# Two cross-attention layers with layer norm, Fourier mixing and ternary projection

A Trainium2 kernel in raw Bass, and a series of changes to it. Each change is traced through the code, then its result is given.

The kernel first runs a setup block, which scales each tensor named in `SPLITS` by its absolute maximum and splits it into two fp16 parts. The list `SPLITS` fixes the order of these splits: the vector engine finds the maximum, GpSimd reduces it over the partitions, the scalar engine writes the high part and the vector engine writes the low part, with `absmax_ready`, `scale_ready`, `hi_done` and `lo_done` counting the steps. The tensor engine multiplies from the two places of `w_hl` into `kbank` and `vbank`, and SP stores the split keys and values to DRAM. A second block then walks over the eight batch items in a pipeline of the stages "W", "X", "Y" and "Z". Inside a block, order between engines comes from explicit semaphore counts such as `bank_full`, `bank_free` and `prep`.

## The inputs

The reference program's inputs, by name, type and shape:

~~~text
x: float32 [8, 512, 512]
ctx_1024: float32 [8, 77, 512]
mask_BxS2_ik0: int32 [8, 77]
L0_xattn_q_w: float32 [512, 512]
L0_xattn_q_b: float32 [512]
L0_xattn_k_w: float32 [512, 512]
L0_xattn_k_b: float32 [512]
L0_xattn_v_w: float32 [512, 512]
L0_xattn_v_b: float32 [512]
L0_ffn_packed_weight: int32 [65536]
L0_ffn_weight_scale: float32 [1]
L0_ffn_bias: float32 [512]
L1_xattn_Wq: float32 [512, 16, 64]
L1_xattn_bq: float32 [16, 64]
L1_xattn_Wk: float32 [512, 16, 64]
L1_xattn_bk: float32 [16, 64]
L1_xattn_Wv: float32 [512, 16, 64]
L1_xattn_bv: float32 [16, 64]
L1_xattn_Wo: float32 [16, 64, 512]
L1_xattn_bo: float32 [512]
L1_ffn_w_freq_real: float32 [512, 512]
L1_ffn_w_freq_imag: float32 [512, 512]
L1_ffn_bias: float32 [512]
~~~

## The kernel

This version passes the check below. Parts that the changes do not touch are left out, as marked.

~~~python
import numpy as np
import concourse.bass as bass
from concourse import mybir
from contextlib import ExitStack
F32 = mybir.dt.float32
F16 = mybir.dt.float16
BF16 = mybir.dt.bfloat16
I32 = mybir.dt.int32
ALU = mybir.AluOpType
ACT = mybir.ActivationFunctionType
AX = mybir.AxisListType
P = 128
B, S, D = 8, 512, 512
KEYS = 77
ROWS = B * KEYS
NT = S // P
ND = D // P
H0, H1 = 32, 64
D1 = 16 * H1
ND1 = D1 // P
G = 4
GK = 4 * KEYS
CH = (GK + 2) // 3
GKP = 3 * CH
RC = (ROWS + P - 1) // P
RL = ROWS - (RC - 1) * P
EPS = 1e-5
MAGIC = 12582912.0
PS = 256.0
BIG = -1e30
# ... lines 31 to 36 left out
A_USES = [[("Y", "t", 0)], [("Z", "out", 0), ("Y", "t", 1)], [("Y", "t", 2)], [("Z", "out", 1), ("Y", "t", 3)],
          [("X", "pv", 0)], [("Z", "out", 2)], [("X", "pv", 1)], [("Z", "out", 3)],
          [("Y", "q", 0), ("X", "pv", 2)], [("Y", "q", 1)]]
M_USES = [("X", "pv", 3), ("Y", "q", 2), ("X", "t", 0), ("Y", "q", 3), ("X", "t", 1), ("Y", "q", 4)]
B_USES = [[("Y", "q", 5), ("X", "t", 2)], [("Y", "q", 6), ("X", "t", 3)], [("Y", "q", 7), ("X", "f", 0), ("X", "f", 1)],
# ... lines 42 to 45 left out
C_USES = [("Y", "pv", 4), ("W", "q", 1), ("Y", "pv", 5), ("W", "q", 2), ("Y", "pv", 6), ("W", "q", 3), ("Y", "pv", 7)]
BANK_ORDER = sum(A_USES, []) + M_USES + sum(B_USES, []) + C_USES
AFTER_W = len(BANK_ORDER) - 1 - BANK_ORDER.index(("W", "q", 3))
HI_ORDER = [u for u in BANK_ORDER if u[:2] in (("Y", "t"), ("Y", "q"), ("Z", "t"), ("W", "t"), ("W", "q"), ("Y", "pv"))]
STAGES = "XYZW"
PER = {s: sum(u[0] == s for u in BANK_ORDER) for s in STAGES}
PER_HI = {s: sum(u[0] == s for u in HI_ORDER) for s in STAGES}
class Iteration:
    def __init__(self, i, present):
        self.i, self.present = i, present
        lag = {"W": -1, "X": 0, "Y": 1, "Z": 2}
# ... lines 57 to 67 left out
    def bank(self, *use):
        k = self.order.index(use)
        return k % 2, self.total(PER) + k
# ... lines 71 to 90 left out
def program(nc, x, ctxT, mask, wq0, bq0, wk0, bk0, wv0, bv0, packed, wscale, bf0,
            wq1, bq1, wk1, bk1, wv1, bv1, wo, bo, wf, bf1, dft, eye, out):
    scr_k0 = nc.dram_tensor("scr_k0", (P, B, 2 * ND * KEYS), F16, kind="Internal").ap()
    scr_k1 = nc.dram_tensor("scr_k1", (P, B, 2 * ND1 * KEYS), F16, kind="Internal").ap()
    scr_v0 = nc.dram_tensor("scr_v0", (RC * P, 4, 2 * G * H0), F16, kind="Internal").ap()
    scr_v1 = nc.dram_tensor("scr_v1", (RC * P, 4, 2 * G * H1), F16, kind="Internal").ap()
    keep = ExitStack()
    with keep:
        def sb(stack, name, shape, dt):
            return stack.enter_context(nc.sbuf_tensor(name, shape, dt))
# ... lines 101 to 131 left out
    a = allmax[:, slot:slot + 1]
    step(dve.tensor_scalar(a, a, 1e-30, 1e37, ALU.max, ALU.min))
    step(dve.tensor_scalar(a.bitcast(I32), a.bitcast(I32), 0x7F800000, None, ALU.bitwise_and))
    step(dve.reciprocal(k["scale"][:, slot:slot + 1], a))
    step(dve.tensor_scalar(k["scale"][:, slot:slot + 1], k["scale"][:, slot:slot + 1], 32.0, None, ALU.mult))
    step(dve.tensor_scalar(k["inv"][:, slot:slot + 1], a, 1.0 / 32.0, None, ALU.mult))
SPLITS = [("WF", 2), ("WQ0", 1), ("CTX", 1), ("WQ1", 2), ("WK0", 1), ("WO", 2), ("M", 1), ("WV0", 1), ("WK1A", 1), ("K0", 1),
          ("WV1A", 1), ("V0", 1), ("WV1B", 1), ("WK1B", 1), ("V1", 2), ("K1", 2)]
NTH = {name: n for n, (name, _) in enumerate(SPLITS)}
def split_count(name, parts=None):
    n = NTH[name]
    return sum(p for _, p in SPLITS[:n]) + (SPLITS[n][1] if parts is None else parts)
def setup(nc, k, ctxT, wk0, bk0, wv0, bv0, wk1, bk1, wv1, bv1, scr_k0, scr_k1, scr_v0, scr_v1,
          mask, wq0, bq0, packed, wscale, bf0, wq1, bq1, wo, bo, wf, bf1, dft, eye):
    here = ExitStack()
    with here:
        def sb(name, shape, dt):
            return here.enter_context(nc.sbuf_tensor(name, shape, dt))
        def sem(name):
            return here.enter_context(nc.semaphore(name))
# ... lines 152 to 175 left out
        kbank = here.enter_context(nc.psum_tensor("a_kbank", [P, 4, D], F32))
        vbank = here.enter_context(nc.psum_tensor("a_vbank", [P, 4, D], F32))
# ... lines 178 to 182 left out
        f_full, f_hi, f_free = sem("a_f_full"), sem("a_f_hi"), sem("a_f_free")
        tern_rows, tern_full, tern_done = sem("a_tern_rows"), sem("a_tern_full"), sem("a_tern_done")
        kout, vout, kfac_ready, part_max = sem("a_kout"), sem("a_vout"), sem("a_kfac_ready"), sem("a_part_max")
        K0N, K1N = 2 * ND, 2 * ND1
        F1, F2 = 2 * ND, 3 * ND
        STAGED = [[("WF", wf[:, 0:ND * D], ND * D), ("WQ0", wq0, ND * D), ("WK0", wk0, ND * D), ("WK1A", wk1[:, :, 0:D], ND * D),
                   ("WV1B", wv1[:, :, D:D1], ND * D)],
                  [("WF", wf[:, ND * D:2 * ND * D], ND * D), ("CTX", ctxT, ND * ROWS), ("WV0", wv0, ND * D),
                   ("WV1A", wv1[:, :, 0:D], ND * D), ("WK1B", wk1[:, :, D:D1], ND * D)]]
        W_PLACE = {"WK0": 0, "WV0": 1, "WK1A": 0, "WK1B": 1, "WV1A": 1, "WV1B": 0}
        PLACE_FREE = {"WK0": (f_full, F1), "WV0": (f_full, F1), "WK1A": (k_full, K0N), "WV1A": (v_full, RC),
                      "WV1B": (k_full, K0N + K1N // 2), "WK1B": (v_full, 2 * RC)}
        SLOT = {"WF": S_WF, "WQ0": S_WQ0, "CTX": S_CTX, "WQ1": S_WQ1, "WO": S_WO, "WK0": S_WK0, "WV0": S_WV0, "M": S_M,
                "WK1A": S_WK1A, "WK1B": S_WK1B, "K0": S_K0, "WV1A": S_WV1A, "V0": S_V0, "WV1B": S_WV1B, "K1": S_K1, "V1": S_V1}
        def flat(t):
            return t.rearrange("p a n -> p (a n)")
        def pieces(name):
            if name == "WF":
                return [[(stage[:, i, 0:ND * D], flat(w_hl[:, i, 0, :, :]), flat(w_hl[:, i, 1, :, :]))] for i in range(2)]
            if name == "CTX":
                return [[(stage[:, 1, :], flat(ctx_hl[:, 0, :, :]), flat(ctx_hl[:, 1, :, :]))]]
            if name == "WQ0":
                return [[(stage[:, 0, 0:ND * D], flat(k["wq0"][:, 0, :, :]), flat(k["wq0"][:, 1, :, :]))]]
            if name == "M":
                return [[(flat(mf), flat(k["m"][:, 0, :, :]), flat(k["m"][:, 1, :, :]))]]
            if name in ("WQ1", "WO"):
                w, src = (k["wq1"], wq1_vs) if name == "WQ1" else (k["wo"], wo_ks)
                n = 2 * ND * D
                return [[(src[:, i * n // 2:(i + 1) * n // 2], flat(w[:, 0, :, :])[:, i * n // 2:(i + 1) * n // 2],
                          flat(w[:, 1, :, :])[:, i * n // 2:(i + 1) * n // 2])] for i in range(2)]
            if name in W_PLACE:
                i = W_PLACE[name]
                return [[(stage[:, i, 0:ND * D], flat(w_hl[:, i, 0, :, :]), flat(w_hl[:, i, 1, :, :]))]]
            if name in ("K0", "K1"):
                m, m0 = (ND, ND) if name == "K0" else (ND1, 0)
                o = ks[:, 0:B * 2 * m * KEYS].rearrange("p (b h m k) -> p h m b k", b=B, h=2, m=m)
                i = kf[:, m0:m0 + m, :].rearrange("p m (b k) -> p m b k", b=B)
                return [[(i[:, j], o[:, 0, j], o[:, 1, j]) for j in range(p * ND, (p + 1) * ND)] for p in range(m // ND)]
            n = D if name == "V0" else D1
            o = vs[:, 0:RC * 2 * n].rearrange("p (r j h d) -> p h (r j) d", r=RC, j=4, h=2)
            i = vf[:, 0:RC * n].rearrange("p (rj d) -> p rj d", d=n // 4)
            cuts = [(0, 4 * RC)] if name == "V0" else [(0, 2 * RC), (2 * RC, 4 * RC)]
            return [[(i[:, a:b], o[:, 0, a:b], o[:, 1, a:b])] for a, b in cuts]
        block = here.enter_context(nc.Block())
        @block.sync
        def _(sp):
            def load(i, n):
                name, src, width = STAGED[i][n]
                if n:
                    sp.wait_ge(lo_done, split_count(STAGED[i][n - 1][0]))
                o = stage[:, i, 0:width]
                if len(src.shape) == 3:
                    o = o.rearrange("p (c n) -> p c n", c=ND)
                sp.dma_start(o, src).then_inc(loaded[i], 16)
            load(0, 0)
            load(1, 0)
            sp.dma_start(pk, packed).then_inc(tern_in, 16)
            sp.dma_start(k["ident"][:, :], eye).then_inc(tern_in, 16)
            sp.dma_start(dft_kf[:, :].bitcast(F16), dft).then_inc(dft_in, 16)
            sp.dma_start(k["bq0"][:, :], bq0).then_inc(small_in, 16)
            sp.dma_start(k["bq1"][:, :], bq1).then_inc(small_in, 16)
            sp.dma_start(mraw.rearrange("o b n -> o (b n)"), mask).then_inc(small_in, 16)
            sp.dma_start(k["factor"][:, F_WSC:F_WSC + 1], wscale.partition_broadcast(P)).then_inc(small_in, 16)
            sp.dma_start(kb0[:, :], bk0).then_inc(small_in, 16)
            sp.dma_start(kb1[:, :], bk1).then_inc(small_in, 16)
            sp.dma_start(vb0[:, :], bv0.partition_broadcast(P)).then_inc(small_in, 16)
            sp.dma_start(vb1[:, :], bv1.partition_broadcast(P)).then_inc(small_in, 16)
            sp.dma_start(k["bo"][:, :], bo.partition_broadcast(P)).then_inc(small_in, 16)
            sp.dma_start(k["bf0"][:, :], bf0.partition_broadcast(P)).then_inc(small_in, 16)
            sp.dma_start(k["bf1"][:, :], bf1.partition_broadcast(P)).then_inc(small_in, 16)
            load(0, 1)
            load(1, 1)
            sp.dma_start(wq1_vs[:, 0:ND * D1], wq1).then_inc(wq1_in, 16)
            load(0, 2)
            sp.wait_ge(tern_full, ND)
            sp.dma_start(wo_ks[:, 0:ND1 * D], wo).then_inc(wo_in, 16)
            load(1, 2)
            load(0, 3)
            load(1, 3)
            sp.wait_ge(lo_done, split_count("K0"))
            sp.dma_start(scr_k0.rearrange("p b n -> p (b n)"), ks[:, 0:B * 2 * ND * KEYS]).then_inc(kout, 16)
            load(0, 4)
            load(1, 4)
            sp.wait_ge(lo_done, split_count("V0"))
            sp.dma_start(scr_v0.rearrange("(r p) j n -> p r (j n)", p=P),
                         vs[:, 0:RC * 2 * D].rearrange("p (r n) -> p r n", r=RC)).then_inc(vout, 16)
            sp.wait_ge(lo_done, split_count("V1"))
            sp.dma_start(scr_v1.rearrange("(r p) j n -> p r (j n)", p=P),
                         vs.rearrange("p (r n) -> p r n", r=RC)).then_inc(vout, 16)
            sp.wait_ge(lo_done, split_count("K1"))
            sp.dma_start(scr_k1.rearrange("p b n -> p (b n)"), ks).then_inc(kout, 16)
            sp.wait_ge(kout, 32)
            sp.wait_ge(vout, 32)
        @block.gpsimd
        def _(pool):
            for n, (name, _) in enumerate(SPLITS):
                s = slice(SLOT[name], SLOT[name] + 1)
                pool.wait_ge(absmax_ready, n + 1)
                pool.partition_all_reduce(allmax[:, s], absmax[:, s], P, bass.bass_isa.ReduceOp.absmax).then_inc(allmax_ready, 1)
        @block.vector
        def _(dve):
# ... lines 284 to 286 left out
            biased = {"WQ0": k["bq0"], "WQ1": k["bq1"]}
            def maximum(name, views=None):
                slot = SLOT[name]
                am = absmax[:, slot:slot + 1]
                if name in arrival:
                    dve.wait_ge(*arrival[name])
                views = views or [p[0][0] for p in pieces(name)]
                if len(views) == 1 and name not in biased:
                    dve.tensor_reduce(am, views[0], AX.X, ALU.max, apply_absolute_value=True).then_inc(absmax_ready, 1)
                    return
                for j, v in enumerate(views):
                    if name == "WF" and j == 0:
                        dve.wait_ge(loaded[0], 16)
                    if name == "WF" and j == 1:
                        dve.wait_ge(loaded[1], 16)
                    last = dve.tensor_reduce(parts[:, slot, j:j + 1], v, AX.X, ALU.max, apply_absolute_value=True)
                step(last)
                n = len(views)
                if name in biased:
                    b = biased[name]
                    step(dve.tensor_reduce(parts[:, slot, n:n + 1], b[:, :], AX.X, ALU.max, apply_absolute_value=True))
                    step(dve.tensor_scalar(parts[:, slot, n:n + 1], parts[:, slot, n:n + 1], 1.0 / 256.0, None, ALU.mult))
                    n += 1
                dve.tensor_reduce(am, parts[:, slot, 0:n], AX.X, ALU.max).then_inc(absmax_ready, 1)
            def part_maximum(name, j, view):
                slot = SLOT[name]
                dve.tensor_reduce(parts[:, slot, j:j + 1], view, AX.X, ALU.max, apply_absolute_value=True).then_inc(part_max, 1)
            def joined_maximum(name, n, done):
                slot = SLOT[name]
                dve.wait_ge(part_max, done)
                dve.tensor_reduce(absmax[:, slot:slot + 1], parts[:, slot, 0:n], AX.X, ALU.max).then_inc(absmax_ready, 1)
            def scaling(name):
                slot = SLOT[name]
                find_scale(dve, step, k, slot, allmax, allmax_ready, NTH[name])
                if name in biased:
                    b = biased[name]
                    step(dve.tensor_scalar(b[:, :], b[:, :], k["scale"][:, slot:slot + 1], None, ALU.mult))
                dve.tensor_copy(allmax[:, slot:slot + 1], k["scale"][:, slot:slot + 1]).then_inc(scale_ready, 1)
            def low(name, only=None):
                slot = SLOT[name]
                for p, part in enumerate(pieces(name)):
                    if only is not None and p != only:
                        continue
                    dve.wait_ge(hi_done, split_count(name, p + 1))
                    for src, hi, lo in part:
                        ins = dve.scalar_tensor_tensor(out=lo, in0=src, scalar=k["scale"][:, slot:slot + 1], in1=hi,
                                                       op0=ALU.mult, op1=ALU.subtract)
                    ins.then_inc(lo_done, 1)
            def split(name):
                maximum(name)
                scaling(name)
                low(name)
# ... lines 339 to 348 left out
            def mask_rows():
# ... lines 350 to 355 left out
                step(dve.tensor_tensor(k["maskall"][:, :, :], mkf,
                                       nval.rearrange("o (b u) -> o b u", u=1).broadcast_to([1, B, KEYS]), ALU.add))
            def fw_low(js):
                for j in js:
                    dve.wait_ge(f_hi, j + 1)
                    dve.scalar_tensor_tensor(out=a_hl[:, j // ND, 1, j % ND, :], in0=kbank[:, j % 4, :], scalar=0.25,
                                             in1=a_hl[:, j // ND, 0, j % ND, :], op0=ALU.mult, op1=ALU.subtract).then_inc(f_free, 1)
            def m_evacuate(js):
                for j in js:
                    dve.wait_ge(f_full, F1 + j + 1)
                    dve.tensor_scalar(mf[:, j, :], kbank[:, j % 4, :], k["factor"][:, F_A:F_A + 1], None, ALU.mult).then_inc(f_free, 1)
            def v_evacuate(slot, bias, n0, col, width, chunks=range(RC)):
                if chunks[0] == 0:
                    step(dve.tensor_tensor(k["factor"][:, F_KV:F_KV + 1], k["inv"][:, S_CTX:S_CTX + 1],
                                           k["inv"][:, slot:slot + 1], ALU.mult))
                for r in chunks:
                    rows = P if r < RC - 1 else RL
                    dve.wait_ge(v_full, n0 + r + 1)
                    dve.scalar_tensor_tensor(out=vf[0:rows, r * width + col:r * width + col + D], in0=vbank[0:rows, (n0 + r) % 4, :],
                                             scalar=k["factor"][0:rows, F_KV:F_KV + 1], in1=bias[0:rows, :],
                                             op0=ALU.mult, op1=ALU.add).then_inc(v_free, 1)
            def factor(slot, a, b, c):
                f = k["factor"][:, slot:slot + 1]
                if b is None:
                    step(dve.tensor_scalar(f, k["inv"][:, a:a + 1], c, None, ALU.mult))
                else:
                    step(dve.tensor_scalar(f, k["inv"][:, a:a + 1], k["inv"][:, b:b + 1], None, ALU.mult))
                    step(dve.tensor_scalar(f, f, c, None, ALU.mult))
# ... lines 384 to 388 left out
            fw_low([0])
            ternary_columns()
            split("WQ0")
            fw_low([1, 2])
            split("CTX")
            fw_low([3, 4])
            maximum("WQ1")
            fw_low([5])
            scaling("WQ1")
            low("WQ1")
            fw_low([6, 7])
            split("WK0")
            split("WO")
            m_evacuate([0, 1, 2, 3])
            dve.wait_ge(f_free, F2)
            split("M")
            split("WV0")
            f = k["factor"][:, F_WSC:F_WSC + 1]
            step(dve.tensor_scalar(f, f, 1.0 / 127.0, None, ALU.mult))
            split("WK1A")
            dve.wait_ge(k_full, 1)
            dve.memset(vf[96:P, (RC - 1) * D:RC * D], 0.0)
            step(dve.memset(vf[96:P, (RC - 1) * D1:RC * D1], 0.0))
            v_evacuate(S_WV0, vb0, 0, 0, D, range(3))
            dve.wait_ge(k_free, K0N)
            maximum("K0", [kf[:, ND:2 * ND, :].rearrange("p m r -> p (m r)")])
            scaling("K0")
            low("K0")
            v_evacuate(S_WV0, vb0, 0, 0, D, range(3, RC))
            split("WV1A")
            dve.wait_ge(v_free, RC)
            maximum("V0", [vf[:, 0:RC * D]])
            scaling("V0")
            low("V0")
            split("WV1B")
            dve.wait_ge(lo_done, split_count("V0"))
            v_evacuate(S_WV1A, vb1[:, 0:D], RC, 0, D1)
            split("WK1B")
            v_evacuate(S_WV1B, vb1[:, D:D1], 2 * RC, D, D1)
            dve.wait_ge(k_free, K0N + K1N // 2)
            part_maximum("K1", 0, kf[:, 0:ND, :].rearrange("p m r -> p (m r)"))
            dve.wait_ge(v_free, 3 * RC)
            maximum("V1", [vf])
            scaling("V1")
            low("V1")
            factor(F_PV0, S_V0, None, 1.0 / PS)
            factor(F_OUT, S_V1, S_WO, 1.0 / PS)
            dve.wait_ge(k_free, K0N + K1N)
            part_maximum("K1", 1, kf[:, ND:ND1, :].rearrange("p m r -> p (m r)"))
            joined_maximum("K1", 2, 2)
            scaling("K1")
            low("K1")
            factor(F_E0, S_WQ0, S_K0, float(H0) ** -0.5)
            factor(F_E1, S_WQ1, S_K1, float(H1) ** -0.5)
        @block.scalar
        def _(act):
            def high(name):
                slot = SLOT[name]
                act.wait_ge(scale_ready, NTH[name] + 1)
                if name in PLACE_FREE:
                    act.wait_ge(*PLACE_FREE[name])
                if name == "K1":
                    act.wait_ge(kout, 16)
                if name == "V1":
                    act.wait_ge(vout, 16)
                for part in pieces(name):
                    for src, hi, lo in part:
                        ins = act.activation(hi, src, ACT.Copy, scale=k["scale"][:, slot:slot + 1])
                    ins.then_inc(hi_done, 1)
            def fw_high(js):
                for j in js:
                    act.wait_ge(f_full, j + 1)
                    act.activation(a_hl[:, j // ND, 0, j % ND, :], kbank[:, j % 4, :], ACT.Copy, scale=0.25).then_inc(f_hi, 1)
            def k_factor(slot, j):
                act.activation(kfac[:, j:j + 1], k["inv"][:, S_CTX:S_CTX + 1], ACT.Copy,
                               scale=k["inv"][:, slot:slot + 1]).then_inc(kfac_ready, 1)
                act.wait_ge(kfac_ready, j + 1)
            def k_evacuate(n0, m0, bias, j, halves):
                for h in halves:
                    m, half, n = h // 2, h % 2, n0 + h
                    act.wait_ge(k_full, n + 1)
                    act.activation(kf[:, m0 + m, half * ROWS // 2:(half + 1) * ROWS // 2], kbank[:, n % 4, 0:ROWS // 2],
                                   ACT.Identity, bias=bias[:, m:m + 1], scale=kfac[:, j:j + 1]).then_inc(k_free, 1)
            high("WF")
            fw_high([0])
            high("WQ0")
            fw_high([1, 2])
            high("CTX")
            fw_high([3, 4, 5])
            high("WQ1")
            fw_high([6, 7])
            for name in ("WK0", "WO", "M"):
                high(name)
            act.wait_ge(small_in, 16 * 11)
            k_factor(S_WK0, 0)
            k_evacuate(0, ND, kb0[:, :], 0, range(0, 4))
            high("WV0")
            k_evacuate(0, ND, kb0[:, :], 0, range(4, 8))
            high("WK1A")
            k_factor(S_WK1A, 1)
            high("K0")
            k_evacuate(K0N, 0, kb1[:, 0:ND], 1, range(0, 4))
            high("WV1A")
            k_evacuate(K0N, 0, kb1[:, 0:ND], 1, range(4, 8))
            for name in ("V0", "WV1B", "WK1B"):
                high(name)
            k_factor(S_WK1B, 2)
            act.wait_ge(lo_done, split_count("K0"))
            k_evacuate(2 * K0N, ND, kb1[:, ND:ND1], 2, range(0, 4))
            high("V1")
            k_evacuate(2 * K0N, ND, kb1[:, ND:ND1], 2, range(4, 8))
            high("K1")
        @block.tensor
        def _(pe):
            def keys(name, n0):
                pe.wait_ge(lo_done, split_count(name))
                for m in range(ND):
                    for half in range(2):
                        n = n0 + 2 * m + half
                        if n >= 4:
                            pe.wait_ge(k_free, n - 3)
                        else:
                            pe.wait_ge(f_free, 2 * ND + n + 1)
                        for c in range(ND):
                            ins = products(pe, kbank[:, n % 4, 0:ROWS // 2],
                                           lambda h: w_hl[:, W_PLACE[name], h, c, m * P:(m + 1) * P],
                                           lambda h: ctx_hl[:, h, c, half * ROWS // 2:(half + 1) * ROWS // 2], c == 0, c == ND - 1)
                        ins.then_inc(k_full, 1)
            def values(name, n0):
                pe.wait_ge(lo_done, split_count(name))
                for r in range(RC):
                    rows, n = (P if r < RC - 1 else RL), n0 + r
                    if n >= 4:
                        pe.wait_ge(v_free, n - 3)
                    for c in range(ND):
                        ins = products(pe, vbank[0:rows, n % 4, :], lambda h: ctx_hl[:, h, c, r * P:r * P + rows],
                                       lambda h: w_hl[:, W_PLACE[name], h, c, :], c == 0, c == ND - 1)
                    ins.then_inc(v_full, 1)
            def ternary():
                pe.wait_ge(tern_rows, 1)
# ... lines 529 to 533 left out
            COS, SIN, NSIN = range(3)
            for j in range(2 * ND):
# ... lines 536 to 539 left out
                for n, (w, f) in enumerate(terms):
                    if j == 0:
                        pe.wait_ge(lo_done, n + 1)
                    for c in range(ND):
                        ins = products(pe, kbank[:, j % 4, :], lambda h: w_hl[:, w, h, c, o * P:(o + 1) * P],
                                       lambda h: dft_hl[:, f, h, c, :], n == 0 and c == 0, n == 1 and c == ND - 1)
                ins.then_inc(f_full, 1)
                if j == 1:
                    ternary()
            for j in range(ND):
                pe.wait_ge(f_free, 2 * ND)
                for part, f in ((0, COS), (1, NSIN)):
                    for c in range(ND):
                        ins = products(pe, kbank[:, j % 4, :], lambda h: a_hl[:, part, h, c, j * P:(j + 1) * P],
                                       lambda h: dft_hl[:, f, h, c, :], part == 0 and c == 0, part == 1 and c == ND - 1)
                ins.then_inc(f_full, 1)
            keys("WK0", 0)
            pe.wait_ge(tern_done, ND)
            values("WV0", 0)
            keys("WK1A", K0N)
            values("WV1A", RC)
            values("WV1B", 2 * RC)
            keys("WK1B", 2 * K0N)
def layers(nc, k, x, scr_k0, scr_k1, scr_v0, scr_v1, out):
    here = ExitStack()
    with here:
        def sb(name, shape, dt):
            return here.enter_context(nc.sbuf_tensor(name, shape, dt))
        def sem(name):
            return here.enter_context(nc.semaphore(name))
# ... lines 570 to 596 left out
        sc = here.enter_context(nc.psum_tensor("scores", [P, 2, 2, D], F32))
        ptb = here.enter_context(nc.psum_tensor("ptb", [P, 2, D], F32))
        wb = here.enter_context(nc.psum_tensor("wb", [P, 2, D], F32))
# ... lines 600 to 613 left out
        PIECES = []
# ... lines 615 to 626 left out
        PREP = 7
        block = here.enter_context(nc.Block())
        @block.sync
        def _(sp):
            def load_k(layer, b):
                scr_k, kl, width = (scr_k0, k0_loaded, 2 * ND * KEYS) if layer == 0 else (scr_k1, k1_loaded, 2 * ND1 * KEYS)
                sp.dma_start(kd[:, :, :, :].rearrange("p h m n -> p (h m n)")[:, 0:width], scr_k[:, b, :]).then_inc(kl, 16)
            def load_v(layer, b):
                for hh, c, r0, k0, n in PIECES:
                    if layer == 0:
                        src = scr_v0[bass.ds(b * KEYS + k0, n), hh, :]
                        sp.dma_start(v0b[r0:r0 + n, c, hh - c, :, :, :].rearrange("p h g d -> p (h g d)"), src).then_inc(v0_loaded, 16)
                    else:
                        src = scr_v1[bass.ds(b * KEYS + k0, n), hh, :]
                        sp.dma_start(v1b[r0:r0 + n, :, :, V1SLOT[hh, c], :].rearrange("p h g d -> p (h g) d"),
                                     src.rearrange("p (q d) -> p q d", d=H1)).then_inc(v1_loaded, 16)
            sp.dma_start(x1[:, :, :], x_v[0]).then_inc(x_loaded, 16)
            load_k(0, 0)
            sp.wait_ge(prep, PREP)
            def body(it, loop):
                i = it.i
                if "Y" in it.present:
                    sp.wait_ge(k0_ready, it.done["X"] + 1 if "X" in it.present else B)
                    load_k(1, it.done["Y"])
                    if not (isinstance(i, int) and i == 1):
                        sp.wait_ge(bank_full, it.bank(*it.order[0])[1])
                    load_v(1, it.done["Y"])
                if it.present == "W":
                    load_v(0, 0)
                elif "W" in it.present:
                    if "Y" in it.present:
                        sp.wait_ge(k1_ready, it.done["Y"] + 1)
                    else:
                        sp.wait_ge(k0_ready, it.done["X"] + 1)
                    load_k(0, it.done["W"])
                    sp.wait_ge(bank_full, it.bank("X", "pv", NT - 1)[1] + 1)
                    load_v(0, it.done["W"])
                    sp.wait_ge(bank_free, it.bank("X", "f", NT - 1)[1] + 1)
                    sp.dma_start(x1[:, :, :], x_v[it.done["W"]]).then_inc(x_loaded, 16)
                if "Z" in it.present:
                    sp.wait_ge(bank_free, it.bank("Z", "f", NT - 1)[1] + 1)
                    sp.dma_start(out_v[it.done["Z"]], x3[:, :, :]).then_inc(stored, 16)
            walk(sp, body)
            sp.wait_ge(stored, 16 * B)
        @block.gpsimd
        def _(pool):
            pool.memset(v0b[:, :, :, :, :, :], 0.0).then_inc(prep, 1)
            pool.memset(v1b[:, :, :, :, :], 0.0).then_inc(prep, 1)
            pool.memset(ones[:, :], 1.0).then_inc(prep, 1)
            pool.memset(mhalf[:, :], -0.5).then_inc(prep, 1)
            for n in range(4):
                last = pool.memset(pr[n][:, :, GK:GKP], 0.0)
            last.then_inc(prep, 1)
            pool.wait_ge(prep, PREP)
            def rstd_of(j, b, tiles=slice(0, NT)):
                pool.wait_ge(ln_var[j], parts(j, b, tiles))
                pool.tensor_tensor(rstd[:, j, tiles], var[:, j, tiles], mhalf[:, tiles], ALU.pow).then_inc(ln_rstd[j], 1)
            def normalise(U, n):
                p = pr[n % 4]
                pool.wait_ge(sums_ready, U + 1)
                v = p[:, :, 0:GK].rearrange("p g (h n) -> p g h n", h=4)
                s = sm[:, n % 4, :].rearrange("p (g h u) -> p g h u", g=2, u=1).broadcast_to([P, 2, 4, KEYS])
                pool.tensor_tensor(v, v, s, ALU.mult).then_inc(probs_ready, 1)
            def add_bias(o, a, bias, ready, normed, b, t):
                if normed is not None:
                    pool.wait_ge(normed, NT * b + t + 1)
                pool.tensor_tensor(o[:, t, :], a[:, t, :], bias[:, :], ALU.add).then_inc(ready, 1)
            def body(it, loop):
                X, Y, Z, Wb = (it.done[s] for s in "XYZW")
                pres = it.present
                if "X" in pres:
                    for u in range(8):
                        if u == 7:
                            rstd_of(1, X, slice(0, 2))
                        normalise(it.unit("X", u), u)
                if "Z" in pres:
                    rstd_of(3, Z)
                for t in range(NT):
                    if t == 2 and "X" in pres:
                        for tile in (0, 1):
                            add_bias(x1, x1, k["bf0"], x1_biased, ln_done[1], X, tile)
                        rstd_of(1, X, slice(2, NT))
                    if "Y" in pres:
                        if t == 0 and "Z" in pres:
                            pool.wait_ge(bank_free, it.bank("Z", "out", NT - 1)[1] + 1)
                        add_bias(x2b, x2, k["bo"], x2_biased, None, Y, t)
                for u in range(8):
                    if "X" in pres and u == 4:
                        rstd_of(2, X)
                    if u == 6 and "W" in pres:
                        rstd_of(0, Wb)
                    if "Y" in pres:
                        normalise(it.unit("Y", u), u)
                    if "X" in pres and u == 0:
                        for tile in (2, 3):
                            add_bias(x1, x1, k["bf0"], x1_biased, ln_done[1], X, tile)
                    if "Z" in pres and 1 <= u <= NT:
                        add_bias(x3, x3, k["bf1"], x3_biased, ln_done[3], Z, u - 1)
            walk(pool, body)
        @block.scalar
        def _(act):
            act.wait_ge(prep, PREP)
            def hi_part(it, use, o, **kw):
                bank, n = it.bank(*use)
                act.wait_ge(bank_full, n + 1)
                src = wb[:, bank, :]
                if len(o.shape) == 3:
# ... lines 734 to 737 left out
            def exp(it, stage, u):
                U = it.unit(stage, u)
                act.wait_ge(shifted, U + 1)
                f = F_E0 if stage == "X" else F_E1
                act.activation(pr[u % 4][:, :, 0:GK], pr[u % 4][:, :, 0:GK], ACT.Exp,
                               scale=k["factor"][:, f:f + 1]).then_inc(exp_done, 1)
            def prT_high(it, stage, u):
                U, (t, h) = it.unit(stage, u), unit_place(stage, u)
                act.wait_ge(prT_full, U + 1)
                o = prT[:, 0, 2 * h:2 * h + 2, :, t * P:(t + 1) * P]
                act.activation(o, ptb[0:CH, :, 0:3 * P].rearrange("p g (c n) -> p g c n", c=3), ACT.Copy,
                               scale=PS).then_inc(prT_hi, 1)
            def diagonal(layer, it, b):
                kd, kb, n, w = (k0d, k0b, 4, H0) if layer == 0 else (k1d, k1b, 2, H1)
# ... lines 752 to 758 left out
            def body(it, loop):
                X, Y, Z, Wb = (it.done[s] for s in "XYZW")
                pres = it.present
                def high(use):
                    stage, what, n = use
                    if what == "t" and stage != "X":
                        transposed(it, stage, n, xT4 if stage == "Z" else xT)
                    elif what == "q":
                        q, bias = (qc, k["bq1"]) if stage == "Y" else (q0T, k["bq0"])
                        hi_part(it, use, q[:, 0, n, :], func=ACT.Identity, bias=bias[:, n:n + 1])
                    elif use[:2] == ("Y", "pv"):
                        hi_part(it, use, qc[:, 0, n, :], func=ACT.Copy)
                def softmax(stage, listed, s):
                    if stage in pres and s >= 2:
                        prT_high(it, stage, s - 2)
                    if stage in pres and s < 8:
                        exp(it, stage, s)
                    for use in it.uses(listed[s]):
                        high(use)
                for s in range(10):
                    softmax("X", A_USES, s)
                    if s == 3 and "Y" in pres:
                        diagonal(1, it, Y)
                for use in it.uses(M_USES):
                    high(use)
                for s in range(10):
                    softmax("Y", B_USES, s)
                    if s == 5 and "W" in pres:
                        diagonal(0, it, Wb)
                for use in it.uses(C_USES):
                    high(use)
            walk(act, body)
        @block.vector
        def _(dve):
            step = Chain(dve, dve_step)
            dve.memset(k0b[:, :, :, :, :], 0.0).then_inc(prep, 1)
            dve.memset(k1b[:, :, :, :, :], 0.0).then_inc(prep, 1)
            dve.wait_ge(prep, PREP)
            def ln_stats(j, src, tiles):
                for t in tiles:
                    last = dve.bn_stats(stats[:, j, t, :], src[:, t, :])
                if tiles[-1] == NT - 1 or (j == 1 and tiles[-1] == 1):
                    step(last)
                    ts = slice(0, NT) if j != 1 else slice(tiles[-1] - 1, tiles[-1] + 1)
                    m, v, h = mean[:, j, ts], var[:, j, ts], half[:, j, ts]
                    e, o = stats[:, j, ts, 1], stats[:, j, ts, 4]
                    dve.tensor_tensor(m, e, o, ALU.add)
                    dve.tensor_tensor(h, e, o, ALU.subtract)
                    step(dve.tensor_tensor(v, stats[:, j, ts, 2], stats[:, j, ts, 5], ALU.add))
                    dve.tensor_scalar(m, m, 0.5, None, ALU.mult)
                    dve.tensor_scalar(v, v, 1.0 / D, EPS, ALU.mult, ALU.add)
                    step(dve.scalar_tensor_tensor(out=h, in0=h, scalar=0.25, in1=h, op0=ALU.mult, op1=ALU.mult))
                    dve.tensor_tensor(v, v, h, ALU.add).then_inc(ln_var[j], 1)
# ... lines 812 to 834 left out
            def lo_part(it, use, lo, hi, bias=0.0):
# ... lines 836 to 842 left out
                else:
                    ins = dve.scalar_tensor_tensor(out=lo, in0=src, scalar=bias, in1=hi, op0=ALU.add, op1=ALU.subtract)
                ins.then_inc(bank_free, 1)
            def add_to(it, use, o, factor, a):
                bank, n = it.bank(*use)
                dve.wait_ge(bank_full, n + 1)
                dve.scalar_tensor_tensor(out=o, in0=wb[:, bank, :], scalar=factor, in1=a,
                                         op0=ALU.mult, op1=ALU.add).then_inc(bank_free, 1)
            def transposed(it, stage, t, o):
                c = slice(t * P, (t + 1) * P)
# ... lines 853 to 855 left out
            def maxima(it, stage, u):
                U = it.unit(stage, u)
# ... lines 858 to 863 left out
            def sums(it, stage, u):
                U = it.unit(stage, u)
# ... lines 866 to 877 left out
            def values0_done(it, t):
                add_to(it, ("X", "pv", t), x1[:, t, :], f[:, F_PV0:F_PV0 + 1], x1[:, t, :])
                dve.wait_ge(bank_free, it.bank("X", "pv", t)[1] + 1)
                ln_stats(1, x1, [t])
            def body(it, loop):
                X, Y, Z, Wb = (it.done[s] for s in "XYZW")
                pres = it.present
                if loop:
                    start = step.count.base + step.count.local
                    step.count.base, step.count.local = start + (it.i - loop[0]) * STEPS_PER_ITERATION, 0
                def low(use):
                    stage, what, n = use
                    if use[:2] == ("X", "t"):
                        bank, before = it.bank(*use)
                        dve.wait_ge(bank_full, before + 1)
                        dve.tensor_copy(qiT[:, :, n * P:(n + 1) * P], wb[:, bank, :].bitcast(BF16)[:, 0:D].rearrange(
                            "p (c n) -> p c n", c=ND)).then_inc(bank_free, 1)
                    elif what == "t":
                        transposed(it, stage, n, xT4 if stage == "Z" else xT)
                    elif what == "q":
                        q, bias = (qc, k["bq1"]) if stage == "Y" else (q0T, k["bq0"])
                        lo_part(it, use, q[:, 1, n, :], q[:, 0, n, :], bias[:, n:n + 1])
                    elif use[:2] == ("X", "pv"):
                        values0_done(it, n)
                    elif use[:2] == ("Y", "pv"):
                        lo_part(it, use, qc[:, 1, n, :], qc[:, 0, n, :])
                    elif what == "out":
                        if n == 0 and not (isinstance(Z, int) and Z == 0):
                            dve.wait_ge(stored, 16 * Z)
                        dve.wait_ge(x2_biased, NT * Z + n + 1)
                        add_to(it, use, x3[:, n, :], f[:, F_OUT:F_OUT + 1], x2b[:, n, :])
                    elif use[:2] == ("X", "f"):
                        dve.wait_ge(x1_biased, NT * X + n + 1)
                        if "Y" in pres:
                            dve.wait_ge(x2_biased, NT * Y + n + 1)
                        add_to(it, use, x2[:, n, :], cscale[:, n:n + 1], x1[:, n, :])
                    else:
                        dve.wait_ge(x3_biased, NT * Z + n + 1)
                        add_to(it, use, x3[:, n, :], k["inv"][:, S_M:S_M + 1], x3[:, n, :])
# ... lines 917 to 924 left out
                for s in range(10):
                    softmax("X", s)
                    if "Z" in pres and s in (3, 5, 7, 8):
                        t = (s - 2) // 2
                        dve.wait_ge(bank_free, it.bank("Z", "out", t)[1] + 1)
                        ln_stats(3, x3, [t])
                    for use in it.uses(A_USES[s]):
# ... lines 932 to 973 left out
        def _(pe):
# ... lines 975 to 1017 left out
            def probs_transpose(it, stage, u):
                U = it.unit(stage, u)
# ... lines 1020 to 1114 left out
STEPS_PER_ITERATION = 5 * 3 + 4 * 8 + NT // 2 * 6
# ... lines 1116 to 1126 left out
def kernel(**inputs):
# ... lines 1128 to 1132 left out
    def flat(w):
        v = blocks(w)
        return v.reshape(P, -1)
# ... lines 1136 to 1166 left out
    for name, v in data.items():
        v = np.ascontiguousarray(v)
        arrays[f"in_{name}"] = v
        args.append(nc.dram_tensor(f"in_{name}", v.shape, mybir.dt.from_np(v.dtype), kind="ExternalInput").ap())
    out = nc.dram_tensor("out_x", (B, S, D), F32, kind="ExternalOutput").ap()
# ... lines 1172 to 1175 left out
~~~

## The check

Each version is built for the chip and then run in the instruction-level simulator with its race detector on. The run must end, and the outputs must be finite and agree with the reference within bounds. A version can fail by a data race (a PSUM bank conflict among them), a semaphore race, a deadlock, NaN or inf, wrong values, a read of memory that it has not written, or a refusal by the build. The simulator fills memory that was never written with NaN and refuses most reads of bytes that still belong to an earlier tile.

## Change 1, to the kernel above

~~~diff
--- before.py
+++ after.py
@@ -392,29 +392,27 @@
             fw_low([1, 2])
             split("CTX")
             fw_low([3, 4])
-            maximum("WQ1")
-            fw_low([5])
-            scaling("WQ1")
-            low("WQ1")
-            fw_low([6, 7])
+            split("WQ1")
+            fw_low([5, 6, 7])
+            split("WO")
             split("WK0")
-            split("WO")
-            m_evacuate([0, 1, 2, 3])
+            m_evacuate([0, 1, 2])
+            split("WV0")
+            m_evacuate([3])
             dve.wait_ge(f_free, F2)
             split("M")
-            split("WV0")
             f = k["factor"][:, F_WSC:F_WSC + 1]
             step(dve.tensor_scalar(f, f, 1.0 / 127.0, None, ALU.mult))
             split("WK1A")
             dve.wait_ge(k_full, 1)
             dve.memset(vf[96:P, (RC - 1) * D:RC * D], 0.0)
             step(dve.memset(vf[96:P, (RC - 1) * D1:RC * D1], 0.0))
-            v_evacuate(S_WV0, vb0, 0, 0, D, range(3))
+            v_evacuate(S_WV0, vb0, 0, 0, D)
+            split("WK1B")
             dve.wait_ge(k_free, K0N)
             maximum("K0", [kf[:, ND:2 * ND, :].rearrange("p m r -> p (m r)")])
             scaling("K0")
             low("K0")
-            v_evacuate(S_WV0, vb0, 0, 0, D, range(3, RC))
             split("WV1A")
             dve.wait_ge(v_free, RC)
             maximum("V0", [vf[:, 0:RC * D]])
~~~

The vector engine's setup code runs its splits in a different order, moving "WO" and "WV0" earlier, adding a second split of "WK1B" ahead of "K0" and regrouping `m_evacuate` and `v_evacuate`, while `SPLITS`, `STAGED` and the other engines stay as they were. Two things are to be checked: whether each count of `absmax_ready`, `hi_done` and `lo_done` still stands for the name that `SPLITS` gives it, and whether "WK1B" can reach `stage` before its split waits for it.

The GpSimd loop `for n, (name, _) in enumerate(SPLITS):` waits for `absmax_ready` at `n + 1` and then reads column `SLOT[name]` of `absmax`. Each `maximum` on the vector engine ends in one increment. "WF", "WQ0", "CTX" and "WQ1" bring the count to 4, and the next increment now comes from `split("WO")`. `SPLITS` holds "WK0" at index 4, so GpSimd passes its wait for 5 and `partition_all_reduce` reads column `S_WK0`. The only printed write of that column is in `maximum("WK0")`, which stands behind `split("WO")` in the vector queue. GpSimd reads bytes of `absmax` that were never written.

"WK1B" is entry 4 of `STAGED[1]`. SP issues `load(1, 4)` behind `sp.wait_ge(lo_done, split_count("K0"))`, a count of 13. The added `split("WK1B")` stands ahead of `low("K0")`, where `lo_done` is 12, so its weights cannot be in `stage`. That is a second fault. The vector queue comes to `split("WO")` many splits earlier, so the read of `absmax` is met first.

Verdict: it reads memory that it has not written, or goes out of bounds.

Result: the version read memory that it had not written, or went out of bounds.

~~~text
RuntimeError: Attempt to read data for sbuf tensor a_absmax (id: 34) accessed memory that's uninitialized
~~~

## Change 2, to the kernel above

~~~diff
--- before.py
+++ after.py
@@ -136,7 +136,7 @@
     step(dve.tensor_scalar(k["scale"][:, slot:slot + 1], k["scale"][:, slot:slot + 1], 32.0, None, ALU.mult))
     step(dve.tensor_scalar(k["inv"][:, slot:slot + 1], a, 1.0 / 32.0, None, ALU.mult))
 SPLITS = [("WF", 2), ("WQ0", 1), ("CTX", 1), ("WQ1", 2), ("WK0", 1), ("WO", 2), ("M", 1), ("WV0", 1), ("WK1A", 1), ("K0", 1),
-          ("WV1A", 1), ("V0", 1), ("WV1B", 1), ("WK1B", 1), ("V1", 2), ("K1", 2)]
+          ("WK1B", 1), ("WV1A", 1), ("V0", 1), ("WV1B", 1), ("K1", 2), ("V1", 2)]
 NTH = {name: n for n, (name, _) in enumerate(SPLITS)}
 def split_count(name, parts=None):
     n = NTH[name]
@@ -186,12 +186,12 @@
         K0N, K1N = 2 * ND, 2 * ND1
         F1, F2 = 2 * ND, 3 * ND
         STAGED = [[("WF", wf[:, 0:ND * D], ND * D), ("WQ0", wq0, ND * D), ("WK0", wk0, ND * D), ("WK1A", wk1[:, :, 0:D], ND * D),
-                   ("WV1B", wv1[:, :, D:D1], ND * D)],
+                   ("WV1A", wv1[:, :, 0:D], ND * D)],
                   [("WF", wf[:, ND * D:2 * ND * D], ND * D), ("CTX", ctxT, ND * ROWS), ("WV0", wv0, ND * D),
-                   ("WV1A", wv1[:, :, 0:D], ND * D), ("WK1B", wk1[:, :, D:D1], ND * D)]]
-        W_PLACE = {"WK0": 0, "WV0": 1, "WK1A": 0, "WK1B": 1, "WV1A": 1, "WV1B": 0}
-        PLACE_FREE = {"WK0": (f_full, F1), "WV0": (f_full, F1), "WK1A": (k_full, K0N), "WV1A": (v_full, RC),
-                      "WV1B": (k_full, K0N + K1N // 2), "WK1B": (v_full, 2 * RC)}
+                   ("WK1B", wk1[:, :, D:D1], ND * D), ("WV1B", wv1[:, :, D:D1], ND * D)]]
+        W_PLACE = {"WK0": 0, "WV0": 1, "WK1A": 0, "WK1B": 1, "WV1A": 0, "WV1B": 1}
+        PLACE_FREE = {"WK0": (f_full, F1), "WV0": (f_full, F1), "WK1A": (k_full, K0N), "WK1B": (v_full, RC),
+                      "WV1A": (k_full, K0N + K1N // 2), "WV1B": (k_full, K0N + K1N)}
         SLOT = {"WF": S_WF, "WQ0": S_WQ0, "CTX": S_CTX, "WQ1": S_WQ1, "WO": S_WO, "WK0": S_WK0, "WV0": S_WV0, "M": S_M,
                 "WK1A": S_WK1A, "WK1B": S_WK1B, "K0": S_K0, "WV1A": S_WV1A, "V0": S_V0, "WV1B": S_WV1B, "K1": S_K1, "V1": S_V1}
         def flat(t):
@@ -259,18 +259,18 @@
             load(1, 2)
             load(0, 3)
             load(1, 3)
+            load(0, 4)
             sp.wait_ge(lo_done, split_count("K0"))
             sp.dma_start(scr_k0.rearrange("p b n -> p (b n)"), ks[:, 0:B * 2 * ND * KEYS]).then_inc(kout, 16)
-            load(0, 4)
             load(1, 4)
             sp.wait_ge(lo_done, split_count("V0"))
             sp.dma_start(scr_v0.rearrange("(r p) j n -> p r (j n)", p=P),
                          vs[:, 0:RC * 2 * D].rearrange("p (r n) -> p r n", r=RC)).then_inc(vout, 16)
+            sp.wait_ge(lo_done, split_count("K1"))
+            sp.dma_start(scr_k1.rearrange("p b n -> p (b n)"), ks).then_inc(kout, 16)
             sp.wait_ge(lo_done, split_count("V1"))
             sp.dma_start(scr_v1.rearrange("(r p) j n -> p r (j n)", p=P),
                          vs.rearrange("p (r n) -> p r n", r=RC)).then_inc(vout, 16)
-            sp.wait_ge(lo_done, split_count("K1"))
-            sp.dma_start(scr_k1.rearrange("p b n -> p (b n)"), ks).then_inc(kout, 16)
             sp.wait_ge(kout, 32)
             sp.wait_ge(vout, 32)
         @block.gpsimd
@@ -415,31 +415,38 @@
             scaling("K0")
             low("K0")
             v_evacuate(S_WV0, vb0, 0, 0, D, range(3, RC))
+            split("WK1B")
             split("WV1A")
             dve.wait_ge(v_free, RC)
             maximum("V0", [vf[:, 0:RC * D]])
             scaling("V0")
             low("V0")
+            dve.wait_ge(k_free, K0N + K1N // 2)
+            part_maximum("K1", 0, kf[:, 0:ND, :].rearrange("p m r -> p (m r)"))
             split("WV1B")
             dve.wait_ge(lo_done, split_count("V0"))
             v_evacuate(S_WV1A, vb1[:, 0:D], RC, 0, D1)
-            split("WK1B")
-            v_evacuate(S_WV1B, vb1[:, D:D1], 2 * RC, D, D1)
-            dve.wait_ge(k_free, K0N + K1N // 2)
-            part_maximum("K1", 0, kf[:, 0:ND, :].rearrange("p m r -> p (m r)"))
-            dve.wait_ge(v_free, 3 * RC)
-            maximum("V1", [vf])
-            scaling("V1")
-            low("V1")
-            factor(F_PV0, S_V0, None, 1.0 / PS)
-            factor(F_OUT, S_V1, S_WO, 1.0 / PS)
             dve.wait_ge(k_free, K0N + K1N)
             part_maximum("K1", 1, kf[:, ND:ND1, :].rearrange("p m r -> p (m r)"))
             joined_maximum("K1", 2, 2)
+            v1 = vf.rearrange("p (r n) -> p r n", r=RC)
             scaling("K1")
-            low("K1")
+            v_evacuate(S_WV1B, vb1[:, D:D1], 2 * RC, D, D1, range(2))
+            low("K1", 0)
+            v_evacuate(S_WV1B, vb1[:, D:D1], 2 * RC, D, D1, range(2, 4))
+            low("K1", 1)
+            dve.wait_ge(v_free, 2 * RC + 4)
+            part_maximum("V1", 0, v1[:, 0:4, :].rearrange("p r n -> p (r n)"))
+            v_evacuate(S_WV1B, vb1[:, D:D1], 2 * RC, D, D1, range(4, RC))
+            dve.wait_ge(v_free, 3 * RC)
+            part_maximum("V1", 1, v1[:, 4, :])
+            joined_maximum("V1", 2, 4)
+            scaling("V1")
+            low("V1")
             factor(F_E0, S_WQ0, S_K0, float(H0) ** -0.5)
             factor(F_E1, S_WQ1, S_K1, float(H1) ** -0.5)
+            factor(F_PV0, S_V0, None, 1.0 / PS)
+            factor(F_OUT, S_V1, S_WO, 1.0 / PS)
         @block.scalar
         def _(act):
             def high(name):
@@ -488,16 +495,17 @@
             k_factor(S_WK1A, 1)
             high("K0")
             k_evacuate(K0N, 0, kb1[:, 0:ND], 1, range(0, 4))
+            high("WK1B")
+            k_evacuate(K0N, 0, kb1[:, 0:ND], 1, range(4, 8))
             high("WV1A")
-            k_evacuate(K0N, 0, kb1[:, 0:ND], 1, range(4, 8))
-            for name in ("V0", "WV1B", "WK1B"):
-                high(name)
             k_factor(S_WK1B, 2)
             act.wait_ge(lo_done, split_count("K0"))
             k_evacuate(2 * K0N, ND, kb1[:, ND:ND1], 2, range(0, 4))
+            high("V0")
+            k_evacuate(2 * K0N, ND, kb1[:, ND:ND1], 2, range(4, 8))
+            high("WV1B")
+            high("K1")
             high("V1")
-            k_evacuate(2 * K0N, ND, kb1[:, ND:ND1], 2, range(4, 8))
-            high("K1")
         @block.tensor
         def _(pe):
             def keys(name, n0):
@@ -557,9 +565,9 @@
             pe.wait_ge(tern_done, ND)
             values("WV0", 0)
             keys("WK1A", K0N)
+            keys("WK1B", 2 * K0N)
             values("WV1A", RC)
             values("WV1B", 2 * RC)
-            keys("WK1B", 2 * K0N)
 def layers(nc, k, x, scr_k0, scr_k1, scr_v0, scr_v1, out):
     here = ExitStack()
     with here:
~~~

Setup is reordered so that both halves of the "K1" weights come before "WV1A" and "WV1B", and "K1" is finished before "V1", with new staging places and waits. Two things are to be checked: whether the vector and scalar engines follow the new `SPLITS` order without a cycle of waits, and whether each `PLACE_FREE` wait covers the last matmul that reads the `w_hl` place being overwritten.

After "WK1A" the list now runs "K0", "WK1B", "WV1A", "V0", "WV1B", "K1", "V1", and the vector engine's maxima and the scalar engine's `high` calls keep that order. `high("WK1B")` follows key groups 8 to 11, which need `lo_done` 12 and `k_free` 8. `values("WV0", 0)` ahead of them needs `v_free` 1, given before "K0". `high("V0")` follows groups 16 to 19, which need `lo_done` 14 and `k_free` 16. `high("WV1B")` follows groups 20 to 23, which need `k_free` 20. SP loads "WV1B" at `lo_done` 14. Each count comes from earlier work, so no cycle closes.

Place 0 of `w_hl` is read by `keys("WK0", 0)` up to `k_full` 8, the wait of "WK1A", and by `keys("WK1A", K0N)` up to 16, the wait of "WV1A". Place 1 is read by `values("WV0", 0)` up to `v_full` 5, the wait of "WK1B", and by `keys("WK1B", 2 * K0N)` up to `k_full` 24, the wait of "WV1B". Each wait covers the last reader.

Verdict: it passes the check.

Result: the version passed the check.

## Change 3, on top of change 2

~~~diff
--- before.py
+++ after.py
@@ -429,13 +429,13 @@
             dve.wait_ge(k_free, K0N + K1N)
             part_maximum("K1", 1, kf[:, ND:ND1, :].rearrange("p m r -> p (m r)"))
             joined_maximum("K1", 2, 2)
+            dve.wait_ge(v_free, 2 * RC)
             v1 = vf.rearrange("p (r n) -> p r n", r=RC)
             scaling("K1")
             v_evacuate(S_WV1B, vb1[:, D:D1], 2 * RC, D, D1, range(2))
             low("K1", 0)
             v_evacuate(S_WV1B, vb1[:, D:D1], 2 * RC, D, D1, range(2, 4))
             low("K1", 1)
-            dve.wait_ge(v_free, 2 * RC + 4)
             part_maximum("V1", 0, v1[:, 0:4, :].rearrange("p r n -> p (r n)"))
             v_evacuate(S_WV1B, vb1[:, D:D1], 2 * RC, D, D1, range(4, RC))
             dve.wait_ge(v_free, 3 * RC)
~~~

The wait on `v_free` for `2 * RC + 4` before the first "V1" `part_maximum` is removed, and a wait for `2 * RC` is placed after `joined_maximum("K1", 2, 2)`. Two things are to be checked: whether the "WV1B" writes of chunks 0 to 3 to `vf` are complete before that `part_maximum` reads them, and whether every `v_free` increment that the new wait needs is issued before it.

The two "WV1B" calls with `range(2)` and `range(2, 4)` write columns 512 to 1023 of chunks 0 to 3 in `vf`. Their increments bring `v_free` to 11 through 14, since `RC` is 5. `part_maximum("V1", 0, ...)` reads all 1024 columns of these chunks on the same engine. In between, the vector engine waits only on `v_full` and `hi_done`. The tensor engine gives `v_full` 14 after `v_free` 10, and `high("K1")` never looks at `v_free`.

The VectorE page of the Trainium skill says that the pipeline flush does not make a same-engine read after write safe. The read of `vf` is unordered against the "WV1B" write of chunk 0, a data race. That page finds no stale data once one operation intervenes, and `low("K1", 1)` puts four there, so the rule broken is the detector's.

The new wait needs 10. "WV0" and "WV1A" give five increments each, all earlier in the queue. It passes, and it covers only those older writes.

Verdict: it fails with a data race.

Result: the version failed with a data race.

~~~text
RaceCondition: Single-core race (core 0)
READ(a_a_vf) without proper synchronization with prior op WRITE(a_a_vf) which is DVE instruction #187, but this READ is only synchronized with DVE instructions through #186.
Prior Instruction I-505 : DVE TensorScalarPtr wait:S[a_v_full]>=11 out=[dt.float32@a_a_vf_set+512:[[5120, 128], [1, 512]]] in=[dt.float32@a_vbank_set+1024:[[2048, 128], [1, 512]], dt.float32@factor_set+6:[[8, 128], [1, 1]], dt.float32@a_vb1_set+512:[[1024, 128], [1, 512]]] op0=AluOpType.mult reverse0=False op1=AluOpType.add reverse1=False apply_transpose=False is_tensor_scalar_addr=False is_scalar_tensor_tensor=True is_tensor_tensor_scan=False negate_second_output=False  update:S[a_v_free]++1
[cut]
~~~

## Change 4, on top of change 2

~~~diff
--- before.py
+++ after.py
@@ -648,8 +648,6 @@
                         src = scr_v1[bass.ds(b * KEYS + k0, n), hh, :]
                         sp.dma_start(v1b[r0:r0 + n, :, :, V1SLOT[hh, c], :].rearrange("p h g d -> p (h g) d"),
                                      src.rearrange("p (q d) -> p q d", d=H1)).then_inc(v1_loaded, 16)
-            sp.dma_start(x1[:, :, :], x_v[0]).then_inc(x_loaded, 16)
-            load_k(0, 0)
             sp.wait_ge(prep, PREP)
             def body(it, loop):
                 i = it.i
@@ -659,17 +657,17 @@
                     if not (isinstance(i, int) and i == 1):
                         sp.wait_ge(bank_full, it.bank(*it.order[0])[1])
                     load_v(1, it.done["Y"])
-                if it.present == "W":
-                    load_v(0, 0)
-                elif "W" in it.present:
+                if "W" in it.present:
                     if "Y" in it.present:
                         sp.wait_ge(k1_ready, it.done["Y"] + 1)
-                    else:
+                    elif "X" in it.present:
                         sp.wait_ge(k0_ready, it.done["X"] + 1)
                     load_k(0, it.done["W"])
-                    sp.wait_ge(bank_full, it.bank("X", "pv", NT - 1)[1] + 1)
+                    if "X" in it.present:
+                        sp.wait_ge(bank_full, it.bank("X", "pv", NT - 1)[1] + 1)
                     load_v(0, it.done["W"])
-                    sp.wait_ge(bank_free, it.bank("X", "f", NT - 1)[1] + 1)
+                    if "X" in it.present:
+                        sp.wait_ge(bank_free, it.bank("X", "f", NT - 1)[1] + 1)
                     sp.dma_start(x1[:, :, :], x_v[it.done["W"]]).then_inc(x_loaded, 16)
                 if "Z" in it.present:
                     sp.wait_ge(bank_free, it.bank("Z", "f", NT - 1)[1] + 1)
~~~

The loads of `x1` and `kd` for the first batch item move from ahead of the `prep` wait into the "W" branch of `body`, whose waits become conditional on "X" being present. Two things are to be checked: whether the first iteration loads item 0 exactly once into `x1`, `kd` and `v0b`, and whether later iterations keep every wait that protects those buffers from being overwritten early.

The lag table gives "W" the value -1 and "X" the value 0, so "W" works one item ahead, and the first iteration holds "W" alone with item 0. The two loads ahead of `prep` are gone. In that iteration neither "Y" nor "X" is present, so every inner wait is skipped, and SP issues `load_k(0, it.done["W"])`, `load_v(0, it.done["W"])` and the `x1` DMA. `sp.wait_ge(prep, PREP)` still orders the memset of `v0b` before them, and the seven increments of `prep` need no load. Item 0 reaches `kd`, `v0b` and `x1` once each.

The old `elif` branch called `it.bank("X", "pv", NT - 1)` without a condition, so each of its iterations holds "X". There the new conditions are all true. `kd` is still guarded by `k1_ready` or `k0_ready`, `v0b` by `bank_full` of the last "X" "pv" product, and `x1` by `bank_free` of the last "X" "f" result. No wait is lost in later iterations.

Verdict: it passes the check.

Result: the version passed the check.

## Change 5, on top of change 4

~~~diff
--- before.py
+++ after.py
@@ -648,6 +648,8 @@
                         src = scr_v1[bass.ds(b * KEYS + k0, n), hh, :]
                         sp.dma_start(v1b[r0:r0 + n, :, :, V1SLOT[hh, c], :].rearrange("p h g d -> p (h g) d"),
                                      src.rearrange("p (q d) -> p q d", d=H1)).then_inc(v1_loaded, 16)
+            sp.dma_start(x1[:, :, :], x_v[0]).then_inc(x_loaded, 16)
+            load_k(0, 0)
             sp.wait_ge(prep, PREP)
             def body(it, loop):
                 i = it.i
@@ -678,6 +680,7 @@
         def _(pool):
             pool.memset(v0b[:, :, :, :, :, :], 0.0).then_inc(prep, 1)
             pool.memset(v1b[:, :, :, :, :], 0.0).then_inc(prep, 1)
+            pool.memset(k0b[:, :, :, :, :], 0.0).then_inc(prep, 1)
             pool.memset(ones[:, :], 1.0).then_inc(prep, 1)
             pool.memset(mhalf[:, :], -0.5).then_inc(prep, 1)
             for n in range(4):
@@ -797,7 +800,6 @@
         @block.vector
         def _(dve):
             step = Chain(dve, dve_step)
-            dve.memset(k0b[:, :, :, :, :], 0.0).then_inc(prep, 1)
             dve.memset(k1b[:, :, :, :, :], 0.0).then_inc(prep, 1)
             dve.wait_ge(prep, PREP)
             def ln_stats(j, src, tiles):
~~~

Loads of `x1` and `kd` for item 0 are added ahead of the `prep` wait, `body` keeps its own loads, and the `k0b` memset moves from the vector engine to GpSimd. Two things are to be checked: whether each count of `x_loaded` and `k0_loaded` still matches the item its consumers wait for, and whether every access to `k0b` is ordered after the moved memset through `prep`.

`load_k(0, 0)` and an `x1` DMA stand ahead of `sp.wait_ge(prep, PREP)`. In the first iteration only "W" is present, and `body` issues `load_k(0, it.done["W"])` for item 0 again. The waits on `k1_ready` and `k0_ready` need "Y" or "X", so SP waits between the two loads only for `prep`, which counts memsets. Both write the same `2 * ND * KEYS` columns of `kd`.

The DMA page of the Trainium skill states that two DMAs on one queue are not ordered in their writes; only the completion semaphore orders them, and nothing here waits on `k0_loaded`. The second write of `kd` races with the first. `x1` is doubled too, but its second DMA follows `load_k` and `load_v`, so `kd` is met first. `k0_loaded` and `x_loaded` also come to 32 for item 0, the count that single loads give after item 1.

`prep` gets six increments from GpSimd and one from the vector engine, which is 7. `diagonal`, which takes `k0b`, runs behind `act.wait_ge(prep, PREP)`, so that place holds.

Verdict: it fails with a data race.

Result: the version failed with a data race.

~~~text
RaceCondition: Single-core race (core 0)
WRITE(kd) without proper synchronization with prior op WRITE(kd) that updates k0_loaded to 16, but this WRITE only waited on k0_loaded >= 0. Both are SDMA packets (numbered per (queue, engine) ring, over the whole run, in the order their producers registered them): prior is packets on HWDGE queue of SP (qSPDynamicHW) engines 0,1,2,3,4,5,6,7,8,9,10,11,12,13,14,15 (#31 on engine 0); current is packets on HWDGE queue of SP (qSPDynamicHW) engines 0,1,2,3,4,5,6,7,8,9,10,11,12,13,14,15 (#32 on engine 0): same ring (engine 0), but no packet from #31 up to (not including) #32 carries DMB or WB, and a  [cut]
[cut]
~~~

## Change 6, on top of change 2

~~~diff
--- before.py
+++ after.py
@@ -680,6 +680,7 @@
         def _(pool):
             pool.memset(v0b[:, :, :, :, :, :], 0.0).then_inc(prep, 1)
             pool.memset(v1b[:, :, :, :, :], 0.0).then_inc(prep, 1)
+            pool.memset(k0b[:, :, :, :, :], 0.0).then_inc(prep, 1)
             pool.memset(ones[:, :], 1.0).then_inc(prep, 1)
             pool.memset(mhalf[:, :], -0.5).then_inc(prep, 1)
             for n in range(4):
@@ -799,7 +800,6 @@
         @block.vector
         def _(dve):
             step = Chain(dve, dve_step)
-            dve.memset(k0b[:, :, :, :, :], 0.0).then_inc(prep, 1)
             dve.memset(k1b[:, :, :, :, :], 0.0).then_inc(prep, 1)
             dve.wait_ge(prep, PREP)
             def ln_stats(j, src, tiles):
~~~

The memset that zeroes `k0b` moves from the vector engine to GpSimd, where it increments `prep` after the memset of `v1b`. Two things are to be checked: whether every engine that writes or reads `k0b` is ordered after the memset on its new engine, and whether the increments of `prep` still add up to `PREP` without an engine waiting on itself.

In the printed code `k0b` is taken up by `diagonal`, in the scalar block, whose first line is `act.wait_ge(prep, PREP)`. The memset on GpSimd carries `.then_inc(prep, 1)`, and a wait for all seven increments cannot pass while this one is missing. The scalar engine's accesses therefore follow the memset whichever engine issues it. GpSimd can reach the buffer: the PSUM page of the Trainium skill gives eight banks of 2 KiB per partition and no GpSimd access to them, and `sc`, `ptb` and `wb` take 4, 2 and 2 of those banks, so `k0b` lies in SBUF.

GpSimd now increments `prep` for `v0b`, `v1b`, `k0b`, `ones`, `mhalf` and the last `pr` memset, which is six. The vector engine keeps one, for `k1b`. The sum is 7, equal to `PREP`. GpSimd reaches `pool.wait_ge(prep, PREP)` after its six, and the vector engine reaches its own wait after its one. Neither holds back an increment behind its wait, so all waits pass.

Verdict: it passes the check.

Result: the version passed the check.
